# Splitting the second LayerNorm's scale-and-shift in the expert stage between GpSimd and VectorE

A Trainium2 kernel in raw Bass, reviewed for correctness before it was run.

## The reference

~~~python
import numpy as np
import jax
import jax.numpy as jnp
def _softmax(x, axis=-1):
    return jax.nn.softmax(x, axis=axis)
def _gelu(x):
    return jax.nn.gelu(x, approximate=True)
def _silu(x):
    return jax.nn.silu(x)
def _sigmoid(x):
    return jax.nn.sigmoid(x)
def _layernorm(x, axis=-1, eps=1e-05):
    m = jnp.mean(x, axis=axis, keepdims=True)
    v = jnp.var(x, axis=axis, keepdims=True)
    return (x - m) / jnp.sqrt(v + eps)
def _scatter_add(tgt, idx, src, axis=0):
    return tgt.at[idx].add(src)
def _segment_sum(src, seg, n):
    return jax.ops.segment_sum(src, seg, n)
kernel_name = 'mk_adaln_d2_jaxref_r8_884275'
def setup_inputs(seed: int=0):
    np.random.seed(seed)
    _w = jnp.asarray
    def _L0_attn_setup():
        import jax, jax.numpy as jnp
        import numpy as np
        B, N, D = (8, 128, 512)
        H = 8
        HEAD_DIM = D // H
        E = HEAD_DIM // H
        key = jax.random.key(seed)
        ks = jax.random.split(key, 7)
        s = 0.02
        return {'x': jax.random.normal(ks[0], (B, N, D), dtype=jnp.float32), 'Wqk_w': jax.random.normal(ks[1], (2 * HEAD_DIM, D), dtype=jnp.float32) * s, 'Wqk_b': jnp.zeros((2 * HEAD_DIM,), dtype=jnp.float32), 'Wv_w': jax.random.normal(ks[2], (HEAD_DIM, D), dtype=jnp.float32) * s, 'Wv_b': jnp.zeros((HEAD_DIM,), dtype=jnp.float32), 'Wo_w': jax.random.normal(ks[3], (D, HEAD_DIM), dtype=jnp.float32) * s, 'Wo_b': jnp.zeros((D,), dtype=jnp.float32)}
    _L0_attn_in = _L0_attn_setup()
    def _L0_ffn_setup():
        import jax, jax.numpy as jnp
        import numpy as np
        NUM_EXPERTS = 8
        D_IN = 512
        D_OUT = 512
        key = jax.random.key(seed)
        k_x, k_gw, k_gb, k_ew, k_eb = jax.random.split(key, 5)
        x = jax.random.normal(k_x, (4, 256, D_IN), dtype=jnp.float32)
        gate_w = jax.random.normal(k_gw, (NUM_EXPERTS, D_IN), dtype=jnp.float32) * 0.02
        gate_b = jax.random.normal(k_gb, (NUM_EXPERTS,), dtype=jnp.float32) * 0.02
        expert_w = jax.random.normal(k_ew, (NUM_EXPERTS, D_OUT, D_IN), dtype=jnp.float32) * 0.02
        expert_b = jax.random.normal(k_eb, (NUM_EXPERTS, D_OUT), dtype=jnp.float32) * 0.02
        return {'x': x, 'gate_w': gate_w, 'gate_b': gate_b, 'expert_w': expert_w, 'expert_b': expert_b}
    _L0_ffn_in = _L0_ffn_setup()
    _L0_c = _w((lambda *s: np.random.randn(*s).astype(np.float32) * 0.05)(1, 512))
    _L0_wmod = _w((lambda *s: np.random.randn(*s).astype(np.float32) * 0.05)(512, 6 * 512) * 512 ** (-0.5))
    def _L1_attn_setup():
        import jax, jax.numpy as jnp
        import numpy as np
        H = 512
        D = 1024
        N = 16
        K = 4
        R = 32
        BATCH = 1
        L = 256
        EPS = 1e-06
        def _rmsnorm(x, w):
            return x * jax.lax.rsqrt(jnp.mean(x * x, axis=-1, keepdims=True) + EPS) * w
        key = jax.random.key(seed)
        ks = jax.random.split(key, 10)
        s = 0.02
        return {'hidden_states': jax.random.normal(ks[0], (BATCH, L, H), jnp.float32), 'W_in': jax.random.normal(ks[1], (2 * D, H), jnp.float32) * s, 'conv_w': jax.random.normal(ks[2], (D, K), jnp.float32) * s, 'conv_b': jax.random.normal(ks[3], (D,), jnp.float32) * s, 'Wx': jax.random.normal(ks[4], (R + 2 * N, D), jnp.float32) * s, 'dt_ln_w': jnp.ones((R,), jnp.float32), 'b_ln_w': jnp.ones((N,), jnp.float32), 'c_ln_w': jnp.ones((N,), jnp.float32), 'Wdt': jax.random.normal(ks[5], (D, R), jnp.float32) * s, 'dt_bias': jax.random.normal(ks[6], (D,), jnp.float32) * s, 'A': -jnp.exp(jax.random.normal(ks[7], (D, N), jnp.float32) * 0.5), 'D_param': jnp.ones((D,), jnp.float32), 'W_out': jax.random.normal(ks[8], (H, D), jnp.float32) * s}
    _L1_attn_in = _L1_attn_setup()
    def _L1_ffn_setup():
        import jax, jax.numpy as jnp
        import numpy as np
        B, L, H, Dh, M = (4, 256, 16, 32, 128)
        D = H * Dh
        key = jax.random.key(seed)
        kx, ku, kd, kp = jax.random.split(key, 4)
        x = jax.random.normal(kx, (B, L, D), dtype=jnp.float32)
        up = jax.random.normal(ku, (H, Dh, M), dtype=jnp.float32)
        down = jax.random.normal(kd, (H, M, Dh), dtype=jnp.float32)
        perm = jax.random.permutation(kp, D)
        return {'x': x, 'up': up, 'down': down, 'perm': perm}
    _L1_ffn_in = _L1_ffn_setup()
    _L1_c = _w((lambda *s: np.random.randn(*s).astype(np.float32) * 0.05)(1, 512))
    _L1_wmod = _w((lambda *s: np.random.randn(*s).astype(np.float32) * 0.05)(512, 6 * 512) * 512 ** (-0.5))
    _d = {'L0_attn_x': _L0_attn_in['x'], 'L0_attn_Wqk_w': _L0_attn_in['Wqk_w'], 'L0_attn_Wqk_b': _L0_attn_in['Wqk_b'], 'L0_attn_Wv_w': _L0_attn_in['Wv_w'], 'L0_attn_Wv_b': _L0_attn_in['Wv_b'], 'L0_attn_Wo_w': _L0_attn_in['Wo_w'], 'L0_attn_Wo_b': _L0_attn_in['Wo_b'], 'L0_ffn_gate_w': _L0_ffn_in['gate_w'], 'L0_ffn_gate_b': _L0_ffn_in['gate_b'], 'L0_ffn_expert_w': _L0_ffn_in['expert_w'], 'L0_ffn_expert_b': _L0_ffn_in['expert_b'], 'L0_c': _L0_c, 'L0_wmod': _L0_wmod, 'L1_attn_W_in': _L1_attn_in['W_in'], 'L1_attn_conv_w': _L1_attn_in['conv_w'], 'L1_attn_conv_b': _L1_attn_in['conv_b'], 'L1_attn_Wx': _L1_attn_in['Wx'], 'L1_attn_dt_ln_w': _L1_attn_in['dt_ln_w'], 'L1_attn_b_ln_w': _L1_attn_in['b_ln_w'], 'L1_attn_c_ln_w': _L1_attn_in['c_ln_w'], 'L1_attn_Wdt': _L1_attn_in['Wdt'], 'L1_attn_dt_bias': _L1_attn_in['dt_bias'], 'L1_attn_A': _L1_attn_in['A'], 'L1_attn_D_param': _L1_attn_in['D_param'], 'L1_attn_W_out': _L1_attn_in['W_out'], 'L1_ffn_up': _L1_ffn_in['up'], 'L1_ffn_down': _L1_ffn_in['down'], 'L1_ffn_perm': _L1_ffn_in['perm'], 'L1_c': _L1_c, 'L1_wmod': _L1_wmod}
    _x0 = _d['L0_attn_x']
    _d['L0_attn_x'] = jax.random.normal(jax.random.fold_in(jax.random.key(seed), 1), (1, 2048, 512), dtype=_x0.dtype)
    del _x0
    return _d
def reference(L0_attn_x, L0_attn_Wqk_w, L0_attn_Wqk_b, L0_attn_Wv_w, L0_attn_Wv_b, L0_attn_Wo_w, L0_attn_Wo_b, L0_ffn_gate_w, L0_ffn_gate_b, L0_ffn_expert_w, L0_ffn_expert_b, L0_c, L0_wmod, L1_attn_W_in, L1_attn_conv_w, L1_attn_conv_b, L1_attn_Wx, L1_attn_dt_ln_w, L1_attn_b_ln_w, L1_attn_c_ln_w, L1_attn_Wdt, L1_attn_dt_bias, L1_attn_A, L1_attn_D_param, L1_attn_W_out, L1_ffn_up, L1_ffn_down, L1_ffn_perm, L1_c, L1_wmod):
    def _L0_attn_ref(x, Wqk_w, Wqk_b, Wv_w, Wv_b, Wo_w, Wo_b):
        import jax, jax.numpy as jnp
        import numpy as np
        B, N, D = (8, 128, 512)
        H = 8
        HEAD_DIM = D // H
        E = HEAD_DIM // H
        b, n, _ = x.shape
        qk = (x @ Wqk_w.T + Wqk_b).reshape(b, n, H, E, 2)
        q = jnp.transpose(qk[..., 0], (0, 2, 1, 3))
        k = jnp.transpose(qk[..., 1], (0, 2, 1, 3))
        v = (x @ Wv_w.T + Wv_b).reshape(b, n, H, E)
        v = jnp.transpose(v, (0, 2, 1, 3))
        scores = jnp.einsum('bhqd,bhkd->bhqk', q, k)
        attn = jax.nn.softmax(scores, axis=-1) / jnp.asarray(HEAD_DIM ** 0.5, x.dtype)
        out = jnp.einsum('bhsl,bhlv->bhsv', attn, v)
        out = jnp.transpose(out, (0, 2, 1, 3)).reshape(b, n, H * E)
        return out @ Wo_w.T + Wo_b
    def _L0_ffn_ref(x, gate_w, gate_b, expert_w, expert_b):
        import jax, jax.numpy as jnp
        import numpy as np
        NUM_EXPERTS = 8
        D_IN = 512
        D_OUT = 512
        orig_shape = x.shape
        xf = x.reshape(-1, x.shape[-1])
        gate_logits = xf @ gate_w.T + gate_b
        gates = jax.nn.softmax(gate_logits, axis=-1)
        selected = jnp.argmax(gates, axis=-1)
        out = jnp.zeros((xf.shape[0], expert_w.shape[1]), dtype=xf.dtype)
        for j in range(expert_w.shape[0]):
            yj = xf @ expert_w[j].T + expert_b[j]
            out = out + jnp.where((selected == j)[:, None], yj, 0.0)
        return out.reshape(*orig_shape[:-1], expert_w.shape[1])
    def _L1_attn_ref(hidden_states, W_in, conv_w, conv_b, Wx, dt_ln_w, b_ln_w, c_ln_w, Wdt, dt_bias, A, D_param, W_out):
        import jax, jax.numpy as jnp
        import numpy as np
        H = 512
        D = 1024
        N = 16
        K = 4
        R = 32
        BATCH = 1
        L = 256
        EPS = 1e-06
        def _rmsnorm(x, w):
            return x * jax.lax.rsqrt(jnp.mean(x * x, axis=-1, keepdims=True) + EPS) * w
        proj = hidden_states @ W_in.T
        u, gate = jnp.split(proj, 2, axis=-1)
        x = jnp.transpose(u, (0, 2, 1))
        x = jax.lax.conv_general_dilated(x, conv_w[:, None, :], window_strides=(1,), padding=[(K - 1, 0)], dimension_numbers=('NCH', 'OIH', 'NCH'), feature_group_count=D)
        u = jax.nn.silu(jnp.transpose(x, (0, 2, 1)) + conv_b)
        ssm_p = u @ Wx.T
        dt, Bm, Cm = jnp.split(ssm_p, [R, R + N], axis=-1)
        dt = _rmsnorm(dt, dt_ln_w)
        Bm = _rmsnorm(Bm, b_ln_w)
        Cm = _rmsnorm(Cm, c_ln_w)
        delta = jax.nn.softplus(dt @ Wdt.T + dt_bias)
        def step(state, xs):
            d_t, B_t, C_t, u_t = xs
            dA = jnp.exp(d_t[..., None] * A)
            state = dA * state + (d_t * u_t)[..., None] * B_t[:, None, :]
            y_t = jnp.einsum('bdn,bn->bd', state, C_t)
            return (state, y_t)
        init = jnp.zeros((hidden_states.shape[0], D, N), hidden_states.dtype)
        xs = (jnp.swapaxes(delta, 0, 1), jnp.swapaxes(Bm, 0, 1), jnp.swapaxes(Cm, 0, 1), jnp.swapaxes(u, 0, 1))
        _, ys = jax.lax.scan(step, init, xs)
        y = jnp.swapaxes(ys, 0, 1) + u * D_param
        y = y * jax.nn.silu(gate)
        return y @ W_out.T
    def _L1_ffn_ref(x, up, down, perm):
        import jax, jax.numpy as jnp
        import numpy as np
        B, L, H, Dh, M = (4, 256, 16, 32, 128)
        D = H * Dh
        b, l, Dm = x.shape
        h, d = (up.shape[0], up.shape[1])
        unperm = jnp.argsort(perm)
        t = x.reshape(b * l, Dm)
        t = t[:, perm]
        t = t.reshape(b * l, h, d)
        t = jnp.einsum('bhd,hdm->bhm', t, up)
        t = jax.nn.gelu(t, approximate=False)
        t = jnp.einsum('bhm,hmd->bhd', t, down)
        t = t.reshape(b * l, h * d)
        t = t[:, unperm]
        out = t.reshape(b, l, Dm)
        return out
    x = L0_attn_x
    mod = (_silu(L0_c) @ L0_wmod).reshape(L0_c.shape[0], 6, 1, -1)
    sa, ca, ga, sb, cb, gb = (mod[:, 0], mod[:, 1], mod[:, 2], mod[:, 3], mod[:, 4], mod[:, 5])
    ga = (2 * (ga >= 0) - 1) * jnp.maximum(jnp.abs(ga), 0.25)
    gb = (2 * (gb >= 0) - 1) * jnp.maximum(jnp.abs(gb), 0.25)
    h = _layernorm(x, axis=-1) * (1 + ca) + sa
    x = x + ga * _L0_attn_ref(h, L0_attn_Wqk_w, L0_attn_Wqk_b, L0_attn_Wv_w, L0_attn_Wv_b, L0_attn_Wo_w, L0_attn_Wo_b)
    h = _layernorm(x, axis=-1) * (1 + cb) + sb
    x = x + gb * _L0_ffn_ref(h, L0_ffn_gate_w, L0_ffn_gate_b, L0_ffn_expert_w, L0_ffn_expert_b)
    mod = (_silu(L1_c) @ L1_wmod).reshape(L1_c.shape[0], 6, 1, -1)
    sa, ca, ga, sb, cb, gb = (mod[:, 0], mod[:, 1], mod[:, 2], mod[:, 3], mod[:, 4], mod[:, 5])
    ga = (2 * (ga >= 0) - 1) * jnp.maximum(jnp.abs(ga), 0.25)
    gb = (2 * (gb >= 0) - 1) * jnp.maximum(jnp.abs(gb), 0.25)
    h = _layernorm(x, axis=-1) * (1 + ca) + sa
    x = x + ga * _L1_attn_ref(h, L1_attn_W_in, L1_attn_conv_w, L1_attn_conv_b, L1_attn_Wx, L1_attn_dt_ln_w, L1_attn_b_ln_w, L1_attn_c_ln_w, L1_attn_Wdt, L1_attn_dt_bias, L1_attn_A, L1_attn_D_param, L1_attn_W_out)
    h = _layernorm(x, axis=-1) * (1 + cb) + sb
    x = x + gb * _L1_ffn_ref(h, L1_ffn_up, L1_ffn_down, L1_ffn_perm)
    return x
_drawn_inputs = setup_inputs
def setup_inputs(seed=0):
    import zlib
    import numpy as np
    out = dict(_drawn_inputs(seed))
    spreads = {'L0_attn_Wqk_b': (0.0, 0.8),
     'L0_attn_Wv_b': (0.0, 0.8),
     'L0_attn_Wo_b': (0.0, 0.1),
     'L1_attn_dt_ln_w': (1.0, 0.6),
     'L1_attn_b_ln_w': (1.0, 0.6),
     'L1_attn_c_ln_w': (1.0, 0.6),
     'L1_attn_D_param': (1.0, 0.6)}
    factors = {'L0_attn_Wqk_w': 8.0,
     'L0_attn_Wv_w': 8.0,
     'L0_attn_Wo_w': 8.0,
     'L0_ffn_expert_b': 8.0,
     'L1_attn_W_in': 8.0,
     'L1_attn_conv_w': 8.0,
     'L1_attn_conv_b': 8.0,
     'L1_attn_Wx': 8.0,
     'L1_attn_Wdt': 8.0,
     'L1_attn_dt_bias': 8.0,
     'L1_attn_A': 8.0,
     'L1_attn_W_out': 8.0}
    for name, (base, spread) in spreads.items():
        noise = np.random.default_rng([zlib.crc32(name.encode()), seed]).standard_normal(out[name].shape)
        drawn = base * np.exp(spread * noise) if base else spread * noise
        out[name] = jnp.asarray(drawn.astype(out[name].dtype))
    for name, factor in factors.items():
        out[name] = (out[name] * factor).astype(out[name].dtype)
    return out
~~~

## The kernel before

This version passed the check below.

Parts that the change does not touch are left out, as marked.

~~~python
from contextlib import ExitStack
import concourse.bass as bass
from concourse import mybir
F32 = mybir.dt.float32
BF16 = mybir.dt.bfloat16
U32 = mybir.dt.uint32
I32 = mybir.dt.int32
ALU = mybir.AluOpType
ACT = mybir.ActivationFunctionType
AX = mybir.AxisListType
P = 128
T = 2048
D = 512
KT = D // P
W = 512
NCH = T // W
HEADS, E = 8, 8
PARTS = 3
PAIRS = PARTS * PARTS
QROWS = PAIRS * E
PAD = slice(64, 96)
EXPERTS = 8
LN_EPS = 1e-5
SHIFT_A, SCALE_A, GATE_A, SHIFT_B, SCALE_B, GATE_B = range(6)
DI = 1024
DT = DI // P
NST = 16
RANK = 32
TAPS = 4
SW = 256
SCH = T // SW
NG = 4
SLOTS = 3
RMS_EPS = 1e-6
MH, MD, MM = 16, 32, 128
def sb_alloc(ctx, nc):
    def sb(name, shape, dt=F32):
        return ctx.enter_context(nc.sbuf_tensor(name, shape, dt))
    return sb
def sem_alloc(ctx, nc, prefix, used=None):
    def sem(name):
        made = ctx.enter_context(nc.semaphore(prefix + "_" + name))
# ... lines 43 to 46 left out
class LayerNorm:
# ... lines 48 to 88 left out
    def deviation(self, act):
        act.wait_ge(self.var_done, 1)
        act.wait_ge(self.sd_set, 1)
        for i in range(NCH):
            r = slice(32 * i, 32 * i + 1)
            self.nc.scalar.activation(self.sd[r, :], self.ps_var[r, :], ACT.Sqrt, bias=self.c.ln_eps[r, 0:1]).then_inc(self.sd_done, 1)
    def turn(self, pe):
        pe.wait_ge(self.sd_done, NCH)
        for t in range(W // P):
            last = self.nc.tensor.transpose(self.ps_sd[:, t * P:(t + 1) * P], self.sd[:, t * P:(t + 1) * P], self.c.ident[:])
        last.then_inc(self.turn_done, 1)
    def inverse(self, dve):
        dve.wait_ge(self.turn_done, 1)
        turned = self.ps_sd.rearrange("p (t i c) -> p i t c", i=NCH, c=32)
        self.nc.vector.reciprocal(self.rstd[:], turned[:, :, :, 0]).then_inc(self.rstd_done, 1)
    def spread(self, pe, i):
        nc = self.nc
        pe.wait_ge(self.rstd_done, 1)
        for t in range(W // P):
            last = nc.tensor.matmul(self.ps_mean[i][:, t * P:(t + 1) * P], self.rstd[:, i, t:t + 1].to_broadcast([P, P]),
                                    self.c.ident[:], start=True, stop=True)
        last.then_inc(self.spread_done, 1)
    def normalise(self, dve, i):
        nc, sl = self.nc, slice(i * W, (i + 1) * W)
        dve.wait_ge(self.spread_done, i + 1)
        nc.vector.tensor_tensor(self.centred[:, :, sl], self.centred[:, :, sl], self.ps_mean[i].unsqueeze(1).to_broadcast([P, KT, W]),
                                ALU.mult).then_inc(self.norm_done, 1)
    def modulate(self, act, i):
        nc = self.nc
        act.wait_ge(self.norm_done, i + 1)
        for k in range(KT):
            last = nc.scalar.activation(self.h[:, i % 2, k, :], self.centred[:, k, i * W:(i + 1) * W], ACT.Identity,
                                        bias=self.shift[:, k:k + 1], scale=self.scale[:, k:k + 1])
        last.then_inc(self.h_done, 1)
class Consts:
    pass
class Modulation:
# ... lines 126 to 151 left out
    def products(self, pe):
# ... lines 153 to 159 left out
        last.then_inc(self.prod_done, 1)
    def rows(self, act):
        act.wait_ge(self.prod_done, 1)
        act.wait_ge(self.row_set, 1)
# ... lines 164 to 174 left out
    def finish(self, dve):
# ... lines 176 to 182 left out
        scales, gates = mod[:, SCALE_A::3, :], mod[:, GATE_A::3, :]
        nc.vector.tensor_scalar(scales, scales, 1.0, None, ALU.add).then_inc(step, 1)
        nc.vector.tensor_scalar(self.sign[:], gates, 0.0, 2.0, ALU.is_ge, ALU.mult).then_inc(step, 1)
        nc.vector.scalar_tensor_tensor(self.mag[:], gates, -1.0, gates, ALU.mult, ALU.max).then_inc(step, 1)
        dve.wait_ge(step, 5)
        nc.vector.tensor_scalar(self.mag[:], self.mag[:], 0.25, None, ALU.max).then_inc(step, 1)
        dve.wait_ge(step, 6)
        nc.vector.tensor_scalar(self.sign[:], self.sign[:], -1.0, None, ALU.add).then_inc(step, 1)
        dve.wait_ge(step, 7)
        nc.vector.tensor_tensor(gates, self.sign[:], self.mag[:], ALU.mult).then_inc(step, 1)
def qkv(nc, d, g, scratch):
    with ExitStack() as ctx:
# ... lines 195 to 203 left out
        psum = ctx.enter_context(nc.psum_tensor("qkv_psum", [P, 8, W], F32))
# ... lines 205 to 218 left out
        SPLITS = 5
        @block.sync
        def _(sp):
# ... lines 222 to 235 left out
            for i in range(NCH):
                sp.wait_ge(split, (i + 1) * SPLITS)
                sp.dma_start(scratch.parts[:, :, i * W:(i + 1) * W].rearrange("s p t -> p s t"),
                             parts[:, i % 2]).then_inc(parts_stored[i % 2], 16)
# ... lines 240 to 242 left out
            for a in range(PARTS):
                rows = slice(a * PARTS * E, (a + 1) * PARTS * E)
                sp.dma_start(g.q0[rows, :], scratch.parts[a, 0:E, :].unsqueeze(0).to_broadcast([PARTS, E, T])).then_inc(first_in, 16)
                sp.dma_start(g.k0[rows, :], scratch.parts[:, HEADS * E:HEADS * E + E, :]).then_inc(first_in, 16)
            sp.wait_ge(first_in, 2 * PARTS * 16)
        @block.tensor
        def _(pe):
# ... lines 250 to 262 left out
            for i in range(NCH):
                h = ln.h[:, i % 2]
                pe.wait_ge(ln.h_done, i + 1)
                if i >= 2:
                    pe.wait_ge(qk_out, i - 1)
# ... lines 268 to 277 left out
                last.then_inc(v_done, 1)
            pe.wait_ge(ln.norm_done, NCH)
            mods[1].products(pe)
            mods[1].columns(pe)
        @block.vector
        def _(dve):
# ... lines 284 to 290 left out
            def split_parts(i):
# ... lines 292 to 295 left out
                if i >= 1:
                    dve.wait_ge(split, i * SPLITS)
                nc.vector.tensor_copy(parts[:, b, 0, :], qk[:, b]).then_inc(split, 1)
                dve.wait_ge(split, i * SPLITS + 1)
                nc.vector.tensor_tensor(rest[:], qk[:, b], parts[:, b, 0, :], ALU.subtract).then_inc(split, 1)
                dve.wait_ge(split, i * SPLITS + 2)
                nc.vector.tensor_copy(parts[:, b, 1, :], rest[:]).then_inc(split, 1)
                dve.wait_ge(split, i * SPLITS + 3)
                nc.vector.tensor_tensor(rest[:], rest[:], parts[:, b, 1, :], ALU.subtract).then_inc(split, 1)
                dve.wait_ge(split, i * SPLITS + 4)
                nc.vector.tensor_copy(parts[:, b, 2, :], rest[:]).then_inc(split, 1)
            for i in range(NCH):
                dve.wait_ge(x_in[i], 16)
# ... lines 309 to 320 left out
        def _(act):
            def out(i):
                act.wait_ge(qk_done, i + 1)
                if i >= 2:
                    act.wait_ge(split, (i - 1) * SPLITS)
                nc.scalar.activation(qk[:, i % 2], ps_qk[i % 2], ACT.Identity, bias=qkb[:, 0:1]).then_inc(qk_out, 1)
                act.wait_ge(v_done, i + 1)
# ... lines 328 to 346 left out
def attention(nc, d, g, scratch):
    KTILES = T // P
    QC = T // W
    UNITS = KTILES * 2
    RING = 4
    MAXES = KTILES * QC
    MB = 3
    VC = 32
    SUM = E
    FIRST = KTILES
    FIRST_MAXES = 2 * FIRST
    AHEAD = 18
    STACK_LOADS = (2 * PAIRS + 1) * 16
    LOWEST = -3.4028234e38
    with ExitStack() as ctx:
# ... lines 362 to 374 left out
        psum = ctx.enter_context(nc.psum_tensor("att_psum", [P, 8, W], F32))
# ... lines 376 to 384 left out
        NEG = 5
# ... lines 386 to 539 left out
        def _(dve):
            nc.vector.memset(negpart[:], 0.0)
            def row_max(hm):
# ... lines 543 to 556 left out
                                        AX.X, ALU.max, negate=True).then_inc(neg_step, 1)
                dve.wait_ge(neg_step, hm * NEG + 1)
                nc.vector.tensor_copy(negpart[:, 0, 0:KTILES], negmax[:]).then_inc(neg_step, 1)
                dve.wait_ge(neg_step, hm * NEG + 2)
                nc.vector.tensor_tensor(negmax[:], negmax[:], negpart[:, 0, 0:KTILES], ALU.subtract).then_inc(neg_step, 1)
                dve.wait_ge(neg_step, hm * NEG + 3)
                nc.vector.tensor_copy(negpart[:, 1, 0:KTILES], negmax[:]).then_inc(neg_step, 1)
                dve.wait_ge(neg_step, hm * NEG + 4)
                dve.wait_ge(neg_stored, hm * 64)
                nc.vector.transpose(negturn[:].rearrange("p s c -> p (s c)"),
                                    negpart[:].rearrange("p s c -> p (s c)")).then_inc(neg_step, 1)
            for hm in range(HEADS):
                row_max(hm)
            dve.wait_ge(sums_moved, 16)
            nc.vector.reciprocal(rec[:], sums[:]).then_inc(rec_done, 1)
def experts(nc, d, g, scratch):
    TT = T // P
    TILES = TT + EXPERTS - 1
    A_BANKS, LAG = 3, 7
    LOADS, YSLOTS, BACKS = 4, 3, 4
    ROW = {w: i for i, w in enumerate((GATE_A, SCALE_B, SHIFT_B, GATE_B))}
    FILLED = 96
    with ExitStack() as ctx:
        sb, sem = sb_alloc(ctx, nc), sem_alloc(ctx, nc, "moe")
        wo = sb("moe_wo", [HEADS * E + 1, D])
        wos = sb("moe_wo_gated", [FILLED, D])
        wg = sb("moe_wg", [P, KT, EXPERTS])
        bg = sb("moe_bg", [P, EXPERTS])
        be = sb("moe_be", [EXPERTS, D])
        bes = sb("moe_be_gated", [EXPERTS, D])
        we = sb("moe_we", [P, EXPERTS, KT, D])
        order = sb("moe_order", [P, 2, P])
        first = sb("moe_first", [P, EXPERTS, TT])
        iota = sb("moe_iota", [P, EXPERTS])
        starts = sb("moe_starts", [P, TT])
        tiles = sb("moe_tiles", [P, TILES])
        rows = sb("moe_rows", [P, len(ROW), D])
        att = sb("moe_att", [FILLED, T])
        rec = sb("moe_rec", [HEADS * E, T])
        turned = rec[0:EXPERTS, :]
        x = sb("moe_x", [P, TT, D])
        h = sb("moe_h", [P, TT, D])
        back = h
# ... lines 600 to 617 left out
        pos = sb("moe_pos", [P, TT])
        pos_int = sb("moe_pos_int", [P, TT], U32)
        zeros = sb("moe_zeros", [P, D])
        srt = sb("moe_sorted", [P, LOADS, D])
        y = sb("moe_y", [P, YSLOTS, D])
        x2t = sb("moe_x2t", [P, KT, W])
        psum = ctx.enter_context(nc.psum_tensor("moe_psum", [P, 8, W], F32))
        ps_rows = [psum[:, b, :] for b in (4, 5, 6, 7)]
        ps_a = [psum[:, b, :] for b in range(A_BANKS)]
        ps_gate = psum[:, 3, 0:TT * EXPERTS]
        ps_ht = [psum[:, b, :] for b in (4, 5)]
        ps_before, ps_total = psum[:, 6, 0:TT * EXPERTS], psum[:, 7, 0:TT * EXPERTS]
        ps_turn = [psum[0:EXPERTS, b, :] for b in range(NCH)]
        ps_bias = [psum[:, b, :] for b in (4, 5)]
        ps_st = [psum[:, b, :] for b in (0, 1)]
        ps_y = [psum[:, b, :] for b in (2, 3, 6)]
        ps_x2 = [psum[:, b, :] for b in (4, 5, 7)]
        weights_in, att_in, experts_in, zeros_set, zeroed = (sem(n) for n in (
            "weights_in", "att_in", "experts_in", "zeros_set", "zeroed"))
        x_in = [sem("x_even_in"), sem("x_odd_in")]
        rows_mm, rows_out, gated, ones_set, att_ready = (sem(n) for n in ("rows_mm", "rows_out", "gated", "ones_set", "att_ready"))
        att_mm, x1_done, stat_done, var_done, sd_done, rstd_done, norm_done, scaled, h_done, ht_mm, ht_out, gate_mm = (sem(n) for n in (
            "att_mm x1_done stat_done var_done sd_done rstd_done norm_done scaled h_done ht_mm ht_out gate_mm").split())
        pick, chosen_done, count_mm, place_step, place_done, owner_done = (sem(n) for n in (
            "pick chosen_done count_mm place_step place_done owner_done").split())
        turn_mm, turned_out, bias_mm, biased = (sem(n) for n in "turn_mm turned_out bias_mm biased".split())
        scattered, st_mm, st_out, y_mm, y_done = (sem(n) for n in "scattered st_mm st_out y_mm y_done".split())
        srt_in = [sem(f"sorted{i}_in") for i in range(LOADS)]
        y_stored = [sem(f"y{i}_stored") for i in range(YSLOTS)]
        back_in = [sem(f"back{i}_in") for i in range(BACKS)]
        x2_done, x2_mm, x2_out, x2_stored = (sem(n) for n in "x2_done x2_mm x2_out x2_stored".split())
        block = ctx.enter_context(nc.Block())
        xdst = scratch.x2.rearrange("(k p) t -> p k t", p=P)
        CONSTS = ((wo, "wo"), (be, "be"), (order, "order"), (first, "first"), (iota, "iota"), (starts, "starts"), (tiles, "tiles"))
        @block.sync
        def _(sp):
            sp.dma_start(att[0:HEADS * E, :], scratch.num).then_inc(att_in, 16)
            sp.dma_start(rec[:], scratch.rec.unsqueeze(1).to_broadcast([HEADS, E, T])).then_inc(att_in, 16)
            sp.dma_start(wg[:], d["wg"].rearrange("(k p) m -> p k m", p=P)).then_inc(weights_in, 16)
            sp.dma_start(bg[:], d["bg"].to_broadcast([P, EXPERTS])).then_inc(weights_in, 16)
            for dst, name in CONSTS:
                sp.dma_start(dst[:], d[name]).then_inc(weights_in, 16)
            for i in range(NCH):
                if i >= 2:
                    sp.wait_ge(x_in[i % 2], 16 * (i // 2))
                sp.dma_start(x[:, i * TT // NCH:(i + 1) * TT // NCH], d["xt"][i * W:(i + 1) * W, :].rearrange("(t p) f -> p t f", p=P)).then_inc(x_in[i % 2], 16)
            for b in range(2):
                sp.wait_ge(x_in[b], 16 * NCH // 2)
            sp.wait_ge(zeros_set, 1)
            sp.dma_start(scratch.sorted_h.rearrange("(j p) f -> p j f", p=P), zeros[:].unsqueeze(1).to_broadcast([P, TILES, D])).then_inc(zeroed, 16)
            for e in range(EXPERTS):
                sp.dma_start(we[:, e], d["we"][e].rearrange("(k p) m -> p k m", p=P)).then_inc(experts_in, 16)
            sp.wait_ge(scattered, 16 * TT)
            for j in range(TILES):
                if j >= LOADS:
                    sp.wait_ge(st_mm, j - LOADS + 1)
                sp.dma_start(srt[:, j % LOADS], scratch.sorted_h[j * P:(j + 1) * P, :]).then_inc(srt_in[j % LOADS], 16)
            for i in range(NCH):
                sp.wait_ge(x2_out, (i + 1) * TT // NCH)
                sp.dma_start(xdst[:, :, i * W:(i + 1) * W], x2t[:]).then_inc(x2_stored, 16)
            sp.wait_ge(x2_stored, 16 * NCH)
        @block.gpsimd
        def _(pool):
            pool.wait_ge(rows_out, len(ROW))
            for t in range(TT):
                pool.wait_ge(norm_done, t + 1)
                nc.gpsimd.tensor_tensor(h[:, t], h[:, t], rows[:, ROW[SCALE_B]], ALU.mult).then_inc(scaled, 1)
                pool.wait_ge(scaled, t + 1)
                nc.gpsimd.tensor_tensor(h[:, t], h[:, t], rows[:, ROW[SHIFT_B]], ALU.add).then_inc(h_done, 1)
            pool.wait_ge(zeroed, 16)
            pool.wait_ge(place_done, 1)
            pool.wait_ge(h_done, TT)
            for t in range(TT):
                pool.indirect_dma_start(scratch.sorted_h, bass.IndirectOffsetOnAxis(ap=pos_int[:, t:t + 1], axis=0), h[:, t], None).then_inc(scattered, 16)
            pool.wait_ge(scattered, 16 * TT)
            for s in range(YSLOTS):
                pool.wait_ge(y_stored[s], 16 * len(range(s, TILES, YSLOTS)))
            for t in range(TT):
                if t >= BACKS:
                    pool.wait_ge(back_in[t % BACKS], 16 * (t // BACKS))
                pool.indirect_dma_start(back[:, t], None, scratch.sorted_y, bass.IndirectOffsetOnAxis(ap=pos_int[:, t:t + 1], axis=0)
                                        ).then_inc(back_in[t % BACKS], 16)
        @block.tensor
        def _(pe):
            for i, which in enumerate(ROW):
                for k in range(KT):
                    last = nc.tensor.matmul(ps_rows[i][:, k * P:(k + 1) * P], g.mod[:, 0, which, k:k + 1].to_broadcast([P, P]), g.ident[:],
                                            start=True, stop=True)
                last.then_inc(rows_mm, 1)
            pe.wait_ge(weights_in, 16 * (len(CONSTS) + 2))
            pe.wait_ge(gated, 2)
            pe.wait_ge(ones_set, 3)
            pe.wait_ge(rows_out, len(ROW))
            for n in range(TT + LAG + 1):
                if n < TT:
                    if n % (TT // NCH) == 0:
                        pe.wait_ge(att_ready, n // (TT // NCH) + 1)
                    if n >= A_BANKS:
                        pe.wait_ge(x1_done, n - A_BANKS + 1)
                    nc.tensor.matmul(ps_a[n % A_BANKS], att[:, n * P:(n + 1) * P], wos[:], start=True, stop=True).then_inc(att_mm, 1)
                t = n - LAG
                if 0 <= t < TT:
                    pe.wait_ge(h_done, t + 1)
                    if t >= 2:
                        pe.wait_ge(ht_out, t - 1)
                    for k in range(KT):
                        last = nc.tensor.transpose(ps_ht[t % 2][:, k * P:(k + 1) * P], h[:, t, k * P:(k + 1) * P], g.ident[:])
                    last.then_inc(ht_mm, 1)
                t = n - LAG - 1
                if 0 <= t < TT:
                    pe.wait_ge(ht_out, t + 1)
                    out = ps_gate[:, t * EXPERTS:(t + 1) * EXPERTS]
                    for k in range(KT):
                        last = nc.tensor.matmul(out, ht[:, t % 2, k * P:(k + 1) * P], wg[:, k, :], start=(k == 0), stop=(k == KT - 1))
                    last.then_inc(gate_mm, 1)
            pe.wait_ge(chosen_done, 1)
            flat = onehot[:].rearrange("p t e -> p (t e)")
# ... lines 735 to 775 left out
        def _(act):
            for i in range(len(ROW)):
                act.wait_ge(rows_mm, i + 1)
                nc.scalar.copy(rows[:, i], ps_rows[i]).then_inc(rows_out, 1)
            for n in range(TT + 4):
                if n < TT:
                    act.wait_ge(var_done, n + 1)
                    nc.scalar.activation(sd[:, n:n + 1], meanvar[:, n, 1:2], ACT.Sqrt, bias=g.ln_eps[:, 0:1]).then_inc(sd_done, 1)
                t = n - 4
                if t >= 0:
                    act.wait_ge(ht_mm, t + 1)
                    if t >= 2:
                        act.wait_ge(gate_mm, t - 1)
                    nc.scalar.copy(ht[:, t % 2], ps_ht[t % 2]).then_inc(ht_out, 1)
            for i in range(NCH):
                act.wait_ge(turn_mm, i + 1)
# ... lines 792 to 795 left out
            for j in range(TILES):
                act.wait_ge(st_mm, j + 1)
                act.wait_ge(gate_mm, TT)
                if j >= 2:
                    act.wait_ge(y_mm, j - 1)
# ... lines 801 to 812 left out
        def _(dve):
# ... lines 814 to 818 left out
            dve.wait_ge(weights_in, 16 * (len(CONSTS) + 2))
            dve.wait_ge(rows_out, len(ROW))
            nc.vector.tensor_tensor(wos[0:HEADS * E + 1], wo[:], rows[0:HEADS * E + 1, ROW[GATE_A]], ALU.mult).then_inc(gated, 1)
            nc.vector.tensor_tensor(bes[:], be[:], rows[0:EXPERTS, ROW[GATE_B]], ALU.mult).then_inc(gated, 1)
            dve.wait_ge(att_in, 32)
            for i in range(NCH):
                sl = slice(i * W, (i + 1) * W)
                nc.vector.scalar_tensor_tensor(att[0:HEADS * E, sl], att[0:HEADS * E, sl], float((HEADS * E) ** -0.5), rec[:, sl],
                                               ALU.mult, ALU.mult).then_inc(att_ready, 1)
            def residual(t):
                if t % (TT // NCH) == 0:
                    i = t // (TT // NCH)
                    dve.wait_ge(x_in[i % 2], 16 * (i // 2 + 1))
                dve.wait_ge(att_mm, t + 1)
                nc.vector.tensor_tensor(x[:, t], x[:, t], ps_a[t % A_BANKS], ALU.add).then_inc(x1_done, 1)
            def statistics(t):
                dve.wait_ge(x1_done, t + 1)
                nc.vector.bn_stats(stat[:, t], x[:, t]).then_inc(stat_done, 1)
            def variance(t):
                dve.wait_ge(stat_done, t + 1)
                nc.vector.bn_aggr(meanvar[:, t], stat[:, t]).then_inc(var_done, 1)
            def inverse(t):
                dve.wait_ge(sd_done, t + 1)
                nc.vector.reciprocal(rstd[:, t:t + 1], sd[:, t:t + 1]).then_inc(rstd_done, 1)
            def normalise(t):
                dve.wait_ge(rstd_done, t + 1)
                nc.vector.tensor_scalar(h[:, t], x[:, t], meanvar[:, t, 0:1], rstd[:, t:t + 1], ALU.subtract, ALU.mult).then_inc(norm_done, 1)
            for n in range(TT + 3):
                if 0 <= n - 2 < TT:
                    inverse(n - 2)
                if n < TT:
                    residual(n)
                if 0 <= n - 1 < TT:
                    variance(n - 1)
                if 0 <= n - 2 < TT:
                    normalise(n - 2)
                if n < TT:
                    statistics(n)
            def step(instruction, semaphore, n):
                instruction.then_inc(semaphore, 1)
                dve.wait_ge(semaphore, n)
            each = [P, TT, EXPERTS]
            dve.wait_ge(gate_mm, TT)
            step(nc.vector.tensor_tensor(logit[:], ps_gate.rearrange("p (t e) -> p t e", e=EXPERTS), bg[:].unsqueeze(1).to_broadcast(each), ALU.add), pick, 1)
            step(nc.vector.tensor_reduce(top[:], logit[:], AX.X, ALU.max), pick, 2)
            step(nc.vector.tensor_tensor(logit[:], logit[:], top[:].unsqueeze(2).to_broadcast(each), ALU.is_equal), pick, 3)
            step(nc.vector.scalar_tensor_tensor(logit[:], logit[:], -float(EXPERTS), iota[:].unsqueeze(1).to_broadcast(each), ALU.mult, ALU.add), pick, 4)
            step(nc.vector.tensor_reduce(chosen[:], logit[:], AX.X, ALU.min), pick, 5)
            step(nc.vector.tensor_scalar(chosen[:], chosen[:], float(EXPERTS), float(EXPERTS - 1), ALU.add, ALU.min), pick, 6)
            nc.vector.tensor_tensor(onehot[:], iota[:].unsqueeze(1).to_broadcast(each), chosen[:].unsqueeze(2).to_broadcast(each),
                                    ALU.is_equal).then_inc(chosen_done, 1)
            dve.wait_ge(count_mm, 1)
            by_expert = [P, EXPERTS, TT]
            step(nc.vector.tensor_copy(total[:], ps_total.rearrange("p (t e) -> p e t", e=EXPERTS)), place_step, 1)
            step(nc.vector.tensor_tensor_scan(upto[:].rearrange("p e t -> p (e t)"), first[:].rearrange("p e t -> p (e t)"),
                                              total[:].rearrange("p e t -> p (e t)"), 0.0, ALU.mult, ALU.add), place_step, 2)
            step(nc.vector.tensor_tensor(place[:], upto[:, :, TT - 1:TT].to_broadcast(by_expert), starts[:].unsqueeze(1).to_broadcast(by_expert),
                                         ALU.is_gt), place_step, 3)
            step(nc.vector.tensor_reduce(count[:], place[:], AX.X, ALU.add), place_step, 4)
            step(nc.vector.tensor_tensor_scan(ends[:], order[:, 1, 0:EXPERTS], count[:], 0.0, ALU.mult, ALU.add), place_step, 5)
# ... lines 879 to 891 left out
            for t in range(TT):
                dve.wait_ge(bias_mm, t + 1)
                nc.vector.tensor_tensor(x[:, t], x[:, t], ps_bias[t % 2], ALU.add).then_inc(biased, 1)
            for j in range(TILES):
                dve.wait_ge(y_mm, j + 1)
                if j >= YSLOTS:
                    dve.wait_ge(y_stored[j % YSLOTS], 16 * (j // YSLOTS))
                nc.vector.tensor_tensor(y[:, j % YSLOTS], ps_y[j % YSLOTS], rows[:, ROW[GATE_B]], ALU.mult).then_inc(y_done, 1)
            dve.wait_ge(biased, TT)
            for t in range(TT):
                dve.wait_ge(back_in[t % BACKS], 16 * (t // BACKS + 1))
                nc.vector.tensor_tensor(x[:, t], x[:, t], back[:, t], ALU.add).then_inc(x2_done, 1)
def state_space(nc, d, g, scratch):
    ROWS = RANK + 2 * NST
    ST = SW // P
    GROUPS = NST // NG
    J = P // 32
    UNITS = DT * GROUPS
    STEP_EXP = J * GROUPS
    HALF = DT // 2
    with ExitStack() as ctx:
# ... lines 913 to 948 left out
        psum = ctx.enter_context(nc.psum_tensor("ssm_psum", [P, 8, W], F32))
# ... lines 950 to 970 left out
        PROJ = {0: 0, 1: 1, 3: 2, 4: 3, 6: 4, 7: 5, 9: 6, 10: 7}
        CARRY = {q + 2: i for q, i in PROJ.items()}
        U_COPY = {q + 4: i for q, i in PROJ.items()}
        SAVE = {q + 5: i for q, i in PROJ.items()}
        CONV = {q + 2: i for q, i in PROJ.items()}
        CONV_OUT = {q + 6: i for q, i in PROJ.items()}
        GATE = {13: 0, 14: 1, 16: 2, 17: 3, 18: 4, 19: 5, 20: 6, 21: 7}
        GATE_OUT = {q + 4: i for q, i in GATE.items()}
        SILU, WX, PROJ_OUT, STAT, RMS, RMS_WIDE, RB, NORMED, GATE_SILU = 16, 15, 19, 17, 21, 21, 19, 22, 27
        Z = {21: 0, 23: 1, 25: 2, 27: 3}
        ABS = {25: 0, 28: 1, 30: 2, 31: 3}
        LOG, DELTA = {28: 0, 31: 1}, 29
        DRIVE_FIRST = 30
        MEAN, CENTRED, SQUARE, VAR, RSTD, BCAST, NORM, H_OUT = 22, 24, 26, 24, 28, 26, 29, 31
        OUT = 24
        RESIDUAL = {OUT + 4 + 2 * m: m for m in range(KT)}
        PAIRS_Z = DT // 2
        BATCH = ((0, 2), (2, DT))
# ... lines 989 to 995 left out
        def _(sp):
            def load_x(c):
                sp.wait_ge(h_done, c)
                sp.dma_start(x[:], xsrc[:, :, c * SW:(c + 1) * SW]).then_inc(x_in, 16)
            def bc_rows(c):
# ... lines 1001 to 1059 left out
        def _(pool):
# ... lines 1061 to 1063 left out
            for t in range(DT):
                for k in range(TAPS):
                    nc.gpsimd.tensor_scalar(conv[:, t, k, :], g.ident[:], convw[:, t, k:k + 1], 0.0, ALU.mult, ALU.add).then_inc(diag_done, 1)
            def drive_input(c, t):
                s = c * DT + t
                pool.wait_ge(delta_done, 2 * c + (1 if t < BATCH[0][1] else 2))
                pool.wait_ge(u_done, c + 1)
                if s >= 2:
                    pool.wait_ge(drive_stored, (s - 1) * 32)
                nc.gpsimd.tensor_tensor(du[:, s % 2], delta[:, t, :], u[:, c % 2, t, :], ALU.mult).then_inc(du_done, 1)
            def gate_y(c, part):
                pool.wait_ge(yraw_done, c * DT + 2 * part + 2)
                pool.wait_ge(gate_done, c + 1)
                sl = slice(2 * part, 2 * part + 2)
                nc.gpsimd.tensor_tensor(y[:, c % 2, sl], y[:, c % 2, sl], gate[:, sl], ALU.mult).then_inc(ygate_done, 1)
            drive_input(0, 0)
            drive_input(0, 1)
            for c in range(SCH):
                for q in range(UNITS):
                    t, gr = q // GROUPS, q % GROUPS
                    Q = c * UNITS + q
# ... lines 1085 to 1091 left out
                    nc.gpsimd.tensor_tensor(scan[:, Q % SLOTS], scan[:, Q % SLOTS],
                                            bc[:, c % 2, 1, gr, :].unsqueeze(1).to_broadcast([P, J, SW]), ALU.mult).then_inc(read_done, 1)
                    c2, t2 = ahead(c, t)
                    if c2 < SCH and q == (DRIVE_FIRST if (c2, t2) == (c + 1, 0) else t * GROUPS + GROUPS - 1):
# ... lines 1096 to 1101 left out
        def _(pe):
# ... lines 1103 to 1109 left out
            def var(c):
                pe.wait_ge(square_done, c + 1)
                for t in range(ST):
                    for k in range(KT):
                        last = nc.tensor.matmul(ps_v[:, t:t + 1], h[:, c % 2, k, t * P:(t + 1) * P], g.inv_d[:, 0:1],
                                                start=(k == 0), stop=(k == KT - 1))
                last.then_inc(var_done, 1)
            def bcast(c):
                pe.wait_ge(rstd_done, c + 1)
                for t in range(ST):
                    last = nc.tensor.matmul(ps_n[:, t * P:(t + 1) * P], rstd[:, t:t + 1].to_broadcast([P, P]), g.ident[:],
                                            start=True, stop=True)
                last.then_inc(bcast_done, 1)
            def project(c, i):
                if i == 0:
                    pe.wait_ge(h_done, c + 1)
                    if c >= 2:
                        pe.wait_ge(gate_out, (c - 1) * DT)
# ... lines 1128 to 1132 left out
            def convolve(c, i):
# ... lines 1134 to 1140 left out
                last.then_inc(conv_done, 1)
            def rows(c):
                pe.wait_ge(u_done, c + 1)
                for t in range(DT):
                    last = nc.tensor.matmul(ps_c[0][0:ROWS, :], wx[:, t, :], u[:, c % 2, t, :], start=(t == 0), stop=(t == DT - 1))
                last.then_inc(wx_done, 1)
            def mean_square(c):
                pe.wait_ge(proj_out, 2 * c + 2)
                for t in range(ST):
                    last = nc.tensor.matmul(ps_v[:, 3 * t:3 * t + 3], normed[:, t * P:(t + 1) * P], group[:], start=True, stop=True)
                last.then_inc(stat_done, 1)
            def rms_bcast(c):
                pe.wait_ge(rwide_done, 3 * (c + 1))
# ... lines 1154 to 1167 left out
            def gate_project(c, i):
# ... lines 1169 to 1172 left out
                for k in range(KT):
                    last = nc.tensor.matmul(ps_p[i % 2], win[:, k, DI + i * P:DI + (i + 1) * P], h[:, c % 2, k, :],
                                            start=(k == 0), stop=(k == KT - 1))
                last.then_inc(gate_mm, 1)
            def output(c, m, half):
                if half == 0:
# ... lines 1179 to 1253 left out
        def _(act):
            def squares(c):
                act.wait_ge(centred_done, c + 1)
                if c >= 2:
                    act.wait_ge(gate_mm, (c - 1) * DT)
                nc.scalar.activation(h[:, c % 2], x[:], ACT.Square).then_inc(square_done, 1)
            def inverse_sd(c):
                act.wait_ge(var_done, c + 1)
                nc.scalar.activation(logv[:], ps_v[:, 0:ST], ACT.Ln, bias=g.ln_eps[:, 0:1]).then_inc(logv_done, 1)
                act.wait_ge(logv_done, c + 1)
                nc.scalar.activation(rstd[:], logv[:], ACT.Exp, scale=-0.5).then_inc(rstd_done, 1)
            def modulate(c):
                act.wait_ge(norm_done, c + 1)
                for k in range(KT):
                    last = nc.scalar.activation(h[:, c % 2, k, :], x[:, k, :], ACT.Identity, bias=shift[:, k:k + 1], scale=scale[:, k:k + 1])
                last.then_inc(h_done, 1)
            def copy_u(c, i):
                act.wait_ge(proj_done, c * DT + i + 1)
# ... lines 1272 to 1293 left out
            def inverse_rms(c):
                act.wait_ge(stat_done, c + 1)
                flat = rms[:].rearrange("p t s -> p (t s)")
                act.wait_ge(rwide_done, 3 * c)
# ... lines 1298 to 1318 left out
            def copy_gate(c, i):
                act.wait_ge(gate_mm, c * DT + i + 1)
                if i == 0 and c >= 1:
                    act.wait_ge(ygate_done, c * HALF)
# ... lines 1323 to 1499 left out
def permuted_mlp(nc, d, g, scratch, out):
    MODS = (SCALE_B, SHIFT_B, GATE_B)
    QUAD = 4
    UPS, HIDS = 3, 2
    with ExitStack() as ctx:
# ... lines 1505 to 1515 left out
        psum = ctx.enter_context(nc.psum_tensor("mlp_psum", [P, 8, W], F32))
# ... lines 1517 to 1527 left out
        QUADS = NCH * KT
# ... lines 1529 to 1628 left out
STAGES = 6
def build(nc, d, out, stages=STAGES):
    scratch = Consts()
    scratch.parts = nc.dram_tensor("parts", [PARTS, 2 * HEADS * E, T], BF16).ap()
    neg = nc.dram_tensor("negmax_rows", [HEADS, 2, T // P, 4, 32], BF16).ap()
# ... lines 1634 to 1637 left out
    scratch.num = nc.dram_tensor("att_num", [HEADS * E, T], F32).ap()
    scratch.den = nc.dram_tensor("att_den", [HEADS, T], F32).ap()
    scratch.rec = nc.dram_tensor("att_den_inv", [HEADS, T], F32).ap()
    scratch.sorted_h = nc.dram_tensor("sorted_rows", [T + (EXPERTS - 1) * P, D], F32).ap()
    scratch.sorted_y = nc.dram_tensor("sorted_results", [T + (EXPERTS - 1) * P, D], F32).ap()
    scratch.x2 = nc.dram_tensor("x_layer0", [D, T], F32).ap()
    scratch.bc = nc.dram_tensor("bc_rows", [2 * NST, SW], F32).ap()
    scratch.drive = nc.dram_tensor("drive_rows", [2, 2, P, SW], F32).ap()
    scratch.x3 = nc.dram_tensor("x_after_ssm", [D, T], F32).ap()
    scratch.modb = nc.dram_tensor("mod_rows", [D, 4], F32).ap()
    with ExitStack() as ctx:
# ... lines 1649 to 1651 left out
        g.out_stored = [ctx.enter_context(nc.semaphore(f"out_{b}_stored")) for b in ("even", "odd")]
# ... lines 1653 to 1658 left out
        with ExitStack() as layer0:
            g.v = layer0.enter_context(nc.sbuf_tensor("v_tokens", [P, T // P * HEADS * E], F32))
            g.q0, g.k0 = (layer0.enter_context(nc.sbuf_tensor(n, [P, T], BF16)) for n in ("q_head0", "k_head0"))
# ... lines 1662 to 1671 left out
def layouts(a):
# ... lines 1673 to 1687 left out
    every = lambda v: np.tile(np.asarray(v, f), (P, 1))
    return {
# ... lines 1690 to 1701 left out
        "select": np.tile(np.eye(32, dtype=f), (NG, 1)),
# ... lines 1703 to 1710 left out
def kernel(**inputs):
# ... lines 1712 to 1716 left out
    d = {k: nc.dram_tensor("in_" + k, a.shape, mybir.dt.from_np(a.dtype), kind="ExternalInput").ap() for k, a in arrays.items()}
    out = nc.dram_tensor("out", [NCH * D, W], F32, kind="ExternalOutput").ap()
# ... lines 1719 to 1723 left out
~~~

## The change

In `experts`, GpSimd applies the adaLN scale and shift to all 16 token tiles with two elementwise passes each, which holds back the transposes and gate matmuls. The change gives every fourth tile (3, 7, 11, 15) to VectorE, which folds the modulation into its own normalisation as two `scalar_tensor_tensor` instructions: `(x - mean) * scale`, then `* rstd + shift`. GpSimd skips the arithmetic for those tiles and only passes on their completion through `h_done`. The counting that TensorE and the scatter rely on therefore stays at one per tile, in tile order.

~~~diff
--- before.py
+++ after.py
@@ -574,8 +574,9 @@
     TILES = TT + EXPERTS - 1
     A_BANKS, LAG = 3, 7
     LOADS, YSLOTS, BACKS = 4, 3, 4
     ROW = {w: i for i, w in enumerate((GATE_A, SCALE_B, SHIFT_B, GATE_B))}
+    DVE_TILES = range(3, TT, 4)
     FILLED = 96
     with ExitStack() as ctx:
         sb, sem = sb_alloc(ctx, nc), sem_alloc(ctx, nc, "moe")
         wo = sb("moe_wo", [HEADS * E + 1, D])
@@ -635,10 +636,10 @@
         weights_in, att_in, experts_in, zeros_set, zeroed = (sem(n) for n in (
             "weights_in", "att_in", "experts_in", "zeros_set", "zeroed"))
         x_in = [sem("x_even_in"), sem("x_odd_in")]
         rows_mm, rows_out, gated, ones_set, att_ready = (sem(n) for n in ("rows_mm", "rows_out", "gated", "ones_set", "att_ready"))
-        att_mm, x1_done, stat_done, var_done, sd_done, rstd_done, norm_done, scaled, h_done, ht_mm, ht_out, gate_mm = (sem(n) for n in (
-            "att_mm x1_done stat_done var_done sd_done rstd_done norm_done scaled h_done ht_mm ht_out gate_mm").split())
+        att_mm, x1_done, stat_done, var_done, sd_done, rstd_done, norm_done, scaled, centred, h_done, ht_mm, ht_out, gate_mm = (sem(n) for n in (
+            "att_mm x1_done stat_done var_done sd_done rstd_done norm_done scaled centred h_done ht_mm ht_out gate_mm").split())
         pick, chosen_done, count_mm, place_step, place_done, owner_done = (sem(n) for n in (
             "pick chosen_done count_mm place_step place_done owner_done").split())
         turn_mm, turned_out, bias_mm, biased = (sem(n) for n in "turn_mm turned_out bias_mm biased".split())
         scattered, st_mm, st_out, y_mm, y_done = (sem(n) for n in "scattered st_mm st_out y_mm y_done".split())
@@ -678,12 +679,17 @@
             sp.wait_ge(x2_stored, 16 * NCH)
         @block.gpsimd
         def _(pool):
             pool.wait_ge(rows_out, len(ROW))
+            modulated = 0
             for t in range(TT):
                 pool.wait_ge(norm_done, t + 1)
+                if t in DVE_TILES:
+                    pool.sem_inc(h_done, 1)
+                    continue
                 nc.gpsimd.tensor_tensor(h[:, t], h[:, t], rows[:, ROW[SCALE_B]], ALU.mult).then_inc(scaled, 1)
-                pool.wait_ge(scaled, t + 1)
+                modulated += 1
+                pool.wait_ge(scaled, modulated)
                 nc.gpsimd.tensor_tensor(h[:, t], h[:, t], rows[:, ROW[SHIFT_B]], ALU.add).then_inc(h_done, 1)
             pool.wait_ge(zeroed, 16)
             pool.wait_ge(place_done, 1)
             pool.wait_ge(h_done, TT)
@@ -841,9 +847,16 @@
                 dve.wait_ge(sd_done, t + 1)
                 nc.vector.reciprocal(rstd[:, t:t + 1], sd[:, t:t + 1]).then_inc(rstd_done, 1)
             def normalise(t):
                 dve.wait_ge(rstd_done, t + 1)
-                nc.vector.tensor_scalar(h[:, t], x[:, t], meanvar[:, t, 0:1], rstd[:, t:t + 1], ALU.subtract, ALU.mult).then_inc(norm_done, 1)
+                if t in DVE_TILES:
+                    nc.vector.scalar_tensor_tensor(h[:, t], x[:, t], meanvar[:, t, 0:1], rows[:, ROW[SCALE_B]],
+                                                   ALU.subtract, ALU.mult).then_inc(centred, 1)
+                else:
+                    nc.vector.tensor_scalar(h[:, t], x[:, t], meanvar[:, t, 0:1], rstd[:, t:t + 1], ALU.subtract, ALU.mult).then_inc(norm_done, 1)
+            def modulate(t):
+                dve.wait_ge(centred, DVE_TILES.index(t) + 1)
+                nc.vector.scalar_tensor_tensor(h[:, t], h[:, t], rstd[:, t:t + 1], rows[:, ROW[SHIFT_B]], ALU.mult, ALU.add).then_inc(norm_done, 1)
             for n in range(TT + 3):
                 if 0 <= n - 2 < TT:
                     inverse(n - 2)
                 if n < TT:
@@ -853,8 +866,10 @@
                 if 0 <= n - 2 < TT:
                     normalise(n - 2)
                 if n < TT:
                     statistics(n)
+                if n - 2 in DVE_TILES:
+                    modulate(n - 2)
             def step(instruction, semaphore, n):
                 instruction.then_inc(semaphore, 1)
                 dve.wait_ge(semaphore, n)
             each = [P, TT, EXPERTS]
~~~

## The check

The check is the build for the chip, then a run in the instruction-level simulator with its race detector on. The run must end, and the outputs must be finite and agree with the reference within bounds. The ways it can end:

A. it passes
B. a data race: two accesses to the same memory (SBUF, PSUM or DRAM) that nothing orders, a PSUM bank conflict among them
C. a semaphore race: a wait that different increments can meet, or an increment or clear that is not ordered with a wait and can change what the wait sees
D. deadlock or hang: instructions wait on each other for ever, whether the build finds the cycle, the simulator stops, or the run times out
E. NaN or inf turns up in an output or on the way
F. wrong values: finite, but they differ from the reference by more than the check allows
G. a read of memory that was never written or still holds another tile's data, or an access out of bounds
H. the build refuses the kernel: no space, an operand or instruction that the hardware rules do not allow, or a check of the builder such as low-precision accumulation
I. the chip stops the program with an error

## The review, before the run

`DVE_TILES = range(3, TT, 4)` with TT = 16 is {3, 7, 11, 15}, so GpSimd keeps 12 tiles.

**Arithmetic.** The old path gives `((x-m)*rstd)*scale + shift` and the new one `((x-m)*scale)*rstd + shift`, the same up to fp32 rounding. Operand order matches the other `scalar_tensor_tensor` uses. All SBUF operands start at partition 0, so no quadrant mismatch arises. Safe.

**VectorE ordering.** `modulate` reads the `h[:, t]` that `normalise` wrote and waits `centred >= DVE_TILES.index(t) + 1`, giving 1, 2, 3, 4 against four increments. `rows` is covered by VectorE's earlier `rows_out` wait, and `rstd` and `meanvar` by the `rstd_done` wait in `normalise`. The calls fall at n = 5, 9, 13, 17, all inside `range(TT + 3)`. Safe.

**`norm_done`.** It gets one increment per tile. `modulate(3)` is issued at n = 5, before `normalise(4)` at n = 6, so value t+1 still means tiles 0..t. All increments come from VectorE instructions in order. Safe.

**`scaled`.** There are 12 increments, and the waits use `modulated` from 1 to 12. Safe.

**Deadlock.** VectorE waits on nothing new from GpSimd, and `h_done` still totals 12 + 4 = 16. The scatter's `pool.wait_ge(h_done, TT)` needs every increment, so it is sound.

**Semaphores and space.** There is one more semaphore and no new buffer.

**`h_done` on intermediate counts** deserves the least trust. Before the change, every increment came from completion of a GpSimd add. Now four come from `pool.sem_inc(h_done, 1)`, a sequencer operation attached to no datapath work. The Trainium skill's PSUM page warns that a sequencer increment waits only for earlier instructions to be dispatched, not completed. It says a completion signal must sit on the producing instruction or on a drain.

Around tile 3 the GpSimd stream is:

- the multiply of tile 2, then a wait on `scaled >= 3`;
- the add of tile 2, which increments `h_done` when it completes;
- a wait on `norm_done >= 4`;
- `sem_inc(h_done, 1)`.

No wait lies between the add of tile 2 and the `sem_inc` that covers that add. The `norm_done` wait concerns VectorE only, and VectorE never waits for GpSimd here. If `norm_done` is already 4, the increment can land while the add is writing `h[:, 2]`.

`h_done` then reads 1 (tile 0) + 1 (tile 1) + 1 (`sem_inc`) = 3. TensorE's `pe.wait_ge(h_done, t + 1)` for t = 2 asks for exactly 3. It can be met by the add of tile 2 or by the `sem_inc` of tile 3. In the second case the transposes read `h[:, 2]` while GpSimd writes it. The same holds for t = 6, 10 and 14.

The window is realistic. The skill's GPSIMD page measures two-input elementwise work at about 2.6 cycles per element, so each 512-element pass takes roughly 1.1 µs and GpSimd tends to trail VectorE. `norm_done` would then often be satisfied already when the add is issued.

The wait for a VectorE tile itself (values 4, 8, 12, 16) is sound. It needs the `sem_inc`, and the next tile's add comes later in program order. The fault is only in the count just before it.

A detector that separates sequencer from engine completion should see two unordered increments able to meet one wait. It may instead report the overlapping access to `h` first. A detector that treats everything on the Pool queue as completing in order would let this through. A `pool.wait_ge(h_done, t)` before the `sem_inc` would close the gap.

Chances: A 20%, B 16%, C 56%, D 1%, E 1%, F 2%, G 1%, H 3%, I 0%.

Forecast: C

## The result

The version failed with a semaphore race.

~~~text
SemaphoreRace: PE (I-5456) waits for semaphore $182 moe_h_done >= 3, which can be met by Pool (I-5238) (incremented it to 3) and also by Pool (I-5240) (incremented it to 4): on hardware the wait may pass after either.
~~~

## The repair

A later version passed the same check. Against the failing version:

~~~diff
--- before.py
+++ after.py
@@ -569,19 +569,19 @@
                 row_max(hm)
             dve.wait_ge(sums_moved, 16)
             nc.vector.reciprocal(rec[:], sums[:]).then_inc(rec_done, 1)
 def experts(nc, d, g, scratch):
     TT = T // P
     TILES = TT + EXPERTS - 1
     A_BANKS, LAG = 3, 7
     LOADS, YSLOTS, BACKS = 4, 3, 4
     ROW = {w: i for i, w in enumerate((GATE_A, SCALE_B, SHIFT_B, GATE_B))}
-    DVE_TILES = range(3, TT, 4)
+    DVE_TILES = range(1, TT, 4)
     FILLED = 96
     with ExitStack() as ctx:
         sb, sem = sb_alloc(ctx, nc), sem_alloc(ctx, nc, "moe")
         wo = sb("moe_wo", [HEADS * E + 1, D])
         wos = sb("moe_wo_gated", [FILLED, D])
         wg = sb("moe_wg", [P, KT, EXPERTS])
         bg = sb("moe_bg", [P, EXPERTS])
         be = sb("moe_be", [EXPERTS, D])
         bes = sb("moe_be_gated", [EXPERTS, D])
@@ -678,18 +678,19 @@
                 sp.dma_start(xdst[:, :, i * W:(i + 1) * W], x2t[:]).then_inc(x2_stored, 16)
             sp.wait_ge(x2_stored, 16 * NCH)
         @block.gpsimd
         def _(pool):
             pool.wait_ge(rows_out, len(ROW))
             modulated = 0
             for t in range(TT):
                 pool.wait_ge(norm_done, t + 1)
                 if t in DVE_TILES:
+                    pool.wait_ge(h_done, t)
                     pool.sem_inc(h_done, 1)
                     continue
                 nc.gpsimd.tensor_tensor(h[:, t], h[:, t], rows[:, ROW[SCALE_B]], ALU.mult).then_inc(scaled, 1)
                 modulated += 1
                 pool.wait_ge(scaled, modulated)
                 nc.gpsimd.tensor_tensor(h[:, t], h[:, t], rows[:, ROW[SHIFT_B]], ALU.add).then_inc(h_done, 1)
             pool.wait_ge(zeroed, 16)
             pool.wait_ge(place_done, 1)
             pool.wait_ge(h_done, TT)
~~~

## Which parts matter

Each of these was run through the same check:

- only the part of the repair at lines 578 to 578 (from `DVE_TILES = range(3, TT, 4)`) of the failing version: failed with a semaphore race, as before
- only the part of the repair at lines 687 to 687 (from `pool.sem_inc(h_done, 1)`) of the failing version: passed the check

## Why

**The fault.** `h_done` counts finished tiles, and TensorE reads it by value: `pe.wait_ge(h_done, t + 1)` before the transposes of `h[:, t]`. That reading holds only if increment number t + 1 cannot land before tile t is complete. The change broke this by mixing two kinds of increment on one semaphore:

- `nc.gpsimd.tensor_tensor(h[:, t], h[:, t], rows[:, ROW[SHIFT_B]], ALU.add).then_inc(h_done, 1)` counts when the GpSimd add completes.
- `pool.sem_inc(h_done, 1)` counts when the Pool sequencer reaches it, tied to no datapath work.

**Counting it out.** With `range(3, TT, 4)`, tiles 0, 1 and 2 are added by GpSimd and tile 3 is the first to be passed on. The adds of tiles 0 and 1 bring `h_done` to 2. Pool then issues the add of tile 2, meets `pool.wait_ge(norm_done, t + 1)` with value 4, and runs `sem_inc`. That wait concerns VectorE's work on tile 3 and says nothing about the add of tile 2. So the add and the `sem_inc` are unordered, and either can move `h_done` from 2 to 3.

In the printed code, the only TensorE wait on `h_done` for the value 3 is the one for t = 2. The tool names exactly that wait, "moe_h_done >= 3", and two Pool increments that can meet it. In the simulated run I-5238 brought the value to 3 and I-5240 to 4. In code order these fit the add of tile 2 and the `sem_inc` of tile 3, with one wait between them. The message gives no source lines, so this matching rests on the count.

By the same arithmetic the waits for 7, 11 and 15 are exposed at tiles 6, 10 and 14. The message names only the first.

**The repair.** The line that removes the fault is `pool.wait_ge(h_done, t)`, placed just before `pool.sem_inc(h_done, 1)`. At that point exactly t increments precede it in Pool's program, one per earlier tile. The value t therefore requires all of them, the preceding add included. The `sem_inc` can then only be increment t + 1. The later adds follow it in Pool's stream.

This is a cure: it creates the missing order and does not merely silence the check. It cannot block for ever, because every increment it needs has already been issued by Pool.

**What the runs of parts decide.** The wait alone, with `range(3, TT, 4)` kept, passed. The move to `range(1, TT, 4)` alone failed with a semaphore race as before. By count it only shifts the race: the add of tile 0 and the `sem_inc` of tile 1 can each bring `h_done` to 1. The new range therefore has nothing to do with the cure.

**Not settled.** No run shows the transposes reading a half-modulated tile, nor how often GpSimd trails VectorE at these points. The effect of the new range on speed is not shown either.

## On a chip

Probably real harm: TensorE could transpose `h[:, 2]` while GpSimd is still adding the shift, which would give wrong gate logits and possibly a wrong expert for some tokens. This rests on the Trainium skill's PSUM page, which says a sequencer-only increment waits for earlier instructions to be dispatched and not completed, and on the code, where no wait covers the add; no chip run is shown.

## The review in hindsight

The forecast was right, and the deciding step was to ask what each increment of `h_done` stands for, beyond whether the total is still 16. The review listed Pool's stream around tile 3 and found that "No wait lies between the add of tile 2 and the `sem_inc` that covers that add". It then worked out that the value 3 has two possible sources.

That is the wait and the pair of increments the tool reported. The suggested `pool.wait_ge(h_done, t)` before the `sem_inc` is the line that alone passed the check.

Its remark that GpSimd "tends to trail VectorE" is an estimate that no run supports. The forecast did not need it, since the missing order is visible in the code whatever the speeds.

## What to carry to other kernels

When work moves to another engine and the old engine keeps the count with a bare `sem_inc`, check that each intermediate value still has one possible last increment; a correct total is not enough. A sequencer increment placed after an engine instruction does not wait for that instruction to complete. Here a wait on the semaphore's own previous value before it gave the missing order, because all the earlier increments came from the same engine's stream; check that this holds before copying it. Moving the start of the range from tile 3 to tile 1 did not remove the race.
